# Two-layer graph network in raw Bass: layer norm, first-25-neighbour max aggregation and masked attention, run as one four-stage software pipeline over 128 node tiles

A Trainium2 kernel in raw Bass, reviewed for correctness before it was run.

## The reference

~~~python
import numpy as np
import jax
import jax.numpy as jnp
def _softmax(x, axis=-1):
    return jax.nn.softmax(x, axis=axis)
def _gelu(x):
    return jax.nn.gelu(x, approximate=True)
def _silu(x):
    return jax.nn.silu(x)
def _sigmoid(x):
    return jax.nn.sigmoid(x)
def _layernorm(x, axis=-1, eps=1e-5):
    m = jnp.mean(x, axis=axis, keepdims=True)
    v = jnp.var(x, axis=axis, keepdims=True)
    return (x - m) / jnp.sqrt(v + eps)
def _scatter_add(tgt, idx, src, axis=0):
    return tgt.at[idx].add(src)
def _segment_sum(src, seg, n):
    return jax.ops.segment_sum(src, seg, n)
kernel_name = 'mk_adj_preln_d2_adj_256_de66d6'
def setup_inputs(seed: int = 0):
    np.random.seed(seed)
    _w = jnp.asarray
    def _rec_inputs():
        import jax
        import jax.numpy as jnp
        _gk = jax.random.key(seed)
        x = -0.0005146 + 1 * jax.random.normal(jax.random.fold_in(_gk, 1), (8, 2048, 256), jnp.float32)
        _w = (1.0 + jnp.arange(2048, dtype=jnp.float32)) ** -0.5
        _w = _w / _w.mean()
        _pij = jnp.clip(0.015625 * _w[:, None] * _w[None, :], 0.0, 1.0)
        _a = jax.random.uniform(jax.random.fold_in(_gk, 2), (8, 2048, 2048)) < _pij
        adj = _a.astype(jnp.int32)
        return x, adj
    x, adj = _rec_inputs()
    def _L0_gnn_setup():
        import jax, jax.numpy as jnp
        import numpy as np
        B, N, C, OUT, S = (4, 2048, 256, 256, 25)
        DENSITY = 0.008
        key = jax.random.key(seed)
        kA, kX, kW = jax.random.split(key, 3)
        A = jax.random.bernoulli(kA, DENSITY, (B, N, N)).astype(jnp.int32)
        X = jax.random.normal(kX, (B, N, C), dtype=jnp.float32)
        W = jax.random.normal(kW, (2 * C, OUT), dtype=jnp.float32) * np.float32(1.0 / np.sqrt(2 * C))
        b = jnp.zeros((OUT,), dtype=jnp.float32)
        return {'A': A, 'X': X, 'W': W, 'b': b}
    _L0_gnn_all = _L0_gnn_setup()
    _L0_gnn_in = {k: v for k, v in _L0_gnn_all.items() if k in ('W', 'b', )}
    del _L0_gnn_all
    def _L1_gnn_setup():
        import jax, jax.numpy as jnp
        import numpy as np
        NEG_BIG = -9000000000000000.0
        ALPHA = 0.2
        key = jax.random.key(seed)
        k1, k2, k3, k4 = jax.random.split(key, 4)
        B, N, Fin, Fout = (8, 2048, 256, 256)
        h = jax.random.normal(k1, (B, N, Fin), dtype=jnp.float32)
        adj = jax.random.randint(k2, (B, N, N), 0, 2, dtype=jnp.int32)
        limW = 1.414 * np.sqrt(6.0 / (Fin + Fout))
        W = jax.random.uniform(k3, (Fin, Fout), jnp.float32, -limW, limW)
        lima = 1.414 * np.sqrt(6.0 / (2 * Fout + 1))
        a = jax.random.uniform(k4, (2 * Fout, 1), jnp.float32, -lima, lima)
        return {'h': h, 'adj': adj, 'W': W, 'a': a}
    _L1_gnn_all = _L1_gnn_setup()
    _L1_gnn_in = {k: v for k, v in _L1_gnn_all.items() if k in ('W', 'a', )}
    del _L1_gnn_all
    return {
        "x": x,
        "adj": adj,
        "L0_gnn_W": _L0_gnn_in["W"],
        "L0_gnn_b": _L0_gnn_in["b"],
        "L1_gnn_W": _L1_gnn_in["W"],
        "L1_gnn_a": _L1_gnn_in["a"],
    }
def reference(x, adj, L0_gnn_W, L0_gnn_b, L1_gnn_W, L1_gnn_a):
    import jax
    import jax.numpy as jnp
    def _L0_gnn_ref(A, X, W, b):
        import jax, jax.numpy as jnp
        import numpy as np
        B, N, C, OUT, S = (4, 2048, 256, 256, 25)
        DENSITY = 0.008
        mask = A != 0
        neg_inf = jnp.float32(-jnp.inf)
        pri = -jnp.arange(N, dtype=jnp.float32)
        scores = jnp.where(mask, pri, neg_inf)
        vals, idx = jax.lax.top_k(scores, S)
        valid = vals > neg_inf
        feats = jax.vmap(lambda x, i: x[i])(X, idx)
        feats = jnp.where(valid[..., None], feats, neg_inf)
        agg = feats.max(axis=2)
        degree = mask.sum(axis=-1)
        agg = jnp.where((degree <= S)[..., None], jnp.maximum(agg, 0.0), agg)
        h = jnp.concatenate([X, agg], axis=-1)
        out = jax.nn.relu(jnp.einsum('bnf,fo->bno', h, W) + b)
        return out
    def _L1_gnn_ref(h, adj, W, a):
        import jax, jax.numpy as jnp
        import numpy as np
        NEG_BIG = -9000000000000000.0
        ALPHA = 0.2
        Fout = W.shape[1]
        wh = jnp.einsum('bni,io->bno', h, W)
        a1 = a[:Fout, 0]
        a2 = a[Fout:, 0]
        s1 = wh @ a1
        s2 = wh @ a2
        e = jax.nn.leaky_relu(s1[:, :, None] + s2[:, None, :], negative_slope=ALPHA)
        e = jnp.where(adj > 0, e, NEG_BIG)
        attention = jax.nn.softmax(e, axis=2)
        h_prime = jnp.einsum('bmn,bno->bmo', attention, wh)
        return h_prime
    h = jnp.maximum(_layernorm(x, axis=-1), 0.0)
    x = x + _L0_gnn_ref(adj, h, L0_gnn_W, L0_gnn_b)
    h = jnp.maximum(_layernorm(x, axis=-1), 0.0)
    x = x + _L1_gnn_ref(h, adj, L1_gnn_W, L1_gnn_a)
    return x
_drawn_inputs = setup_inputs
def setup_inputs(seed=0):
    import zlib
    import numpy as np
    out = dict(_drawn_inputs(seed))
    spreads = {'L0_gnn_b': (0.0, 0.1)}
    factors = {}
    for name, (base, spread) in spreads.items():
        noise = np.random.default_rng([zlib.crc32(name.encode()), seed]).standard_normal(out[name].shape)
        drawn = base * np.exp(spread * noise) if base else spread * noise
        out[name] = jnp.asarray(drawn.astype(out[name].dtype))
    for name, factor in factors.items():
        out[name] = (out[name] * factor).astype(out[name].dtype)
    return out
~~~

## The kernel

A first version; none has passed the check yet.

The kernel computes both pre-norm residual layers in one pass over 128 tiles of 128 nodes, with stages for normalising, picking neighbours, updating and attending staggered by 18, 2 and 18 steps. Neighbours are found by four max-8 rounds over fp16 countdown keys, and their rows are gathered from a DRAM table that holds one extra zero row per graph. Attention adds a bf16 off-mask to broadcast scores, exponentiates, transposes on the PE and multiplies by features carrying a ones column, so the softmax sum falls out of the same matmul. Every hand-over between engines is a hand-counted monotone semaphore, and long phases run as `Fori` loops of two steps.

~~~python
from contextlib import ExitStack
import concourse.bass as bass
from concourse import mybir
P = 128
GRAPHS, NODES, CH = 8, 2048, 256
PICKS = 25
TILES_PER_GRAPH = NODES // P
TILES = GRAPHS * TILES_PER_GRAPH
TABLE_ROWS = NODES + 1
ROUNDS = (PICKS + 7) // 8
NORM_LEAD, UPDATE_LAG, ATTEND_LAG = 18, 2, 18
LN_EPS = 1e-5
NEWTON_STEPS = 3
ROOT_GUESS = 0x5F3759DF
LN_OPS = 4 + 3 * NEWTON_STEPS
LEAKY_SLOPE = 0.2
NEG_BIG = -9e15
CHUNKS = NODES // 512
PHASES = [
    (-NORM_LEAD, 2 - NORM_LEAD, "n"),
    (2 - NORM_LEAD, 0, "n"),
    (0, UPDATE_LAG, "np"),
    (UPDATE_LAG, UPDATE_LAG + 2, "npu"),
    (UPDATE_LAG + 2, ATTEND_LAG, "npu"),
    (ATTEND_LAG, ATTEND_LAG + 2, "npua"),
    (ATTEND_LAG + 2, TILES - NORM_LEAD, "npua"),
    (TILES - NORM_LEAD, TILES, "pua"),
    (TILES, TILES + UPDATE_LAG, "ua"),
    (TILES + UPDATE_LAG, TILES + ATTEND_LAG, "a"),
]
def run_steps(eng, body):
    for first, end, stages in PHASES:
        if end - first == 2:
            body(first, 0, stages)
            body(first, 1, stages)
            continue
        with eng.Fori(0, (end - first) // 2) as pair:
            body(pair * 2 + first, 0, stages)
            body(pair * 2 + first, 1, stages)
def wait(eng, sem, count):
    if not isinstance(count, int) or count > 0:
        eng.wait_ge(sem, count)
def graph_layers(nc, x, adj, w0, b0, w1, a1, out):
    fp32, bf16, fp16 = mybir.dt.float32, mybir.dt.bfloat16, mybir.dt.float16
    i32, u32 = mybir.dt.int32, mybir.dt.uint32
    ALU = mybir.AluOpType
    ACT = mybir.ActivationFunctionType
    AX = mybir.AxisListType
    x_rows = x.rearrange("g n c -> (g n) c")
    adj_rows = adj.rearrange("g n m -> (g n) m")
    out_rows = out.rearrange("g n c -> (g n) c")
    table = nc.dram_tensor("table", [GRAPHS * TABLE_ROWS, CH], fp32, kind="Internal").ap()
    x1_rows = nc.dram_tensor("x1_rows", [GRAPHS * NODES, CH], fp32, kind="Internal").ap()
    def tile_rows(rows, tile):
        return rows[bass.ds(tile * P, P), :]
    def table_tile(tile):
        return table[bass.ds(tile * P + tile // TILES_PER_GRAPH, P), :]
    with ExitStack() as ctx:
        def sb(name, shape, dt=fp32):
            return ctx.enter_context(nc.sbuf_tensor(name, shape, dt))
        def ps(name, shape, dt=fp32):
            return ctx.enter_context(nc.psum_tensor(name, shape, dt))
        def sem(name):
            return ctx.enter_context(nc.semaphore(name))
        def sem2(name):
            return [sem(f"{name}{i}") for i in range(2)]
        ident_zero = sb("ident_zero", [P, P])
        ident = sb("ident", [P, P])
        ones = sb("ones", [P, P])
        countdown = sb("countdown", [P, NODES], fp16)
        w0_sb = sb("w0_sb", [P, 4, CH])
        b0_sb = sb("b0_sb", [1, CH])
        w1s = sb("w1s", [P, 2, CH + 1])
        a_bc = sb("a_bc", [P, 2 * CH])
        a_prod = sb("a_prod", [P, CH])
        wa = sb("wa", [P, 4])
        w2_bc = sb("w2_bc", [P, 2, P])
        zero_row = sb("zero_row", [GRAPHS, CH])
        table_base = sb("table_base", [P, GRAPHS])
        table_base_i = sb("table_base_i", [P, GRAPHS], i32)
        x_norm = sb("x_norm", [P, 2, CH])
        h_out = sb("h_out", [P, 2, CH])
        ln_stats = sb("ln_stats", [P, 2, 6])
        ln_mv = sb("ln_mv", [P, 2, 2])
        ln_var = sb("ln_var", [P, 2])
        ln_root = sb("ln_root", [P, 2])
        ln_err = sb("ln_err", [P, 2])
        ln_scale = sb("ln_scale", [P, 2, 2])
        ln_shift = sb("ln_shift", [P, 2, 2])
        adj_pick = sb("adj_pick", [P, NODES], i32)
        keys = sb("keys", [P, 2, NODES], fp16)
        top = sb("top", [P, 8 * ROUNDS], fp16)
        picks = sb("picks", [P, 2, PICKS], u32)
        rows = sb("rows", [P, 2, PICKS * CH])
        x_upd = sb("x_upd", [P, 2, CH])
        h_upd = sb("h_upd", [P, 2, CH])
        agg = sb("agg", [P, CH])
        ha_t = sb("ha_t", [P, 4, P])
        x1 = sb("x1", [P, 2, CH])
        h2 = sb("h2", [P, CH])
        h2_t = sb("h2_t", [P, 2, P])
        wh = sb("wh", [P, 2 * TILES_PER_GRAPH, CH + 1])
        s1 = sb("s1", [P, 2 * TILES_PER_GRAPH])
        s2 = sb("s2", [P, 2 * NODES])
        adj_att = sb("adj_att", [P, NODES], i32)
        off_mask = sb("off_mask", [P, NODES], bf16)
        s2_cur = sb("s2_cur", [P, NODES])
        s2_masked = sb("s2_masked", [P, NODES])
        row_max = sb("row_max", [P, 1])
        s1_cur = sb("s1_cur", [P, 1])
        e = sb("e", [P, NODES])
        e_max = sb("e_max", [P, 1])
        neg_max = sb("neg_max", [P, 1])
        prob_t = sb("prob_t", [P, CHUNKS, 4, P])
        inv_sum = sb("inv_sum", [P, 1])
        x1_att = sb("x1_att", [P, 2, CH])
        result = sb("result", [P, 2, CH])
        ha_ps = ps("ha_ps", [P, 4, P])
        y_ps = ps("y_ps", [P, 512])
        h2_ps = ps("h2_ps", [P, 4, P])
        wh_ps = ps("wh_ps", [P, 512])
        s2_ps = ps("s2_ps", [P, 512])
        pt_ps = [ps(f"pt_ps{i}", [P, 4, P]) for i in range(2)]
        att_ps = ps("att_ps", [P, 512])
        weights_loaded = sem("weights_loaded")
        pool_consts_made = sem("pool_consts_made")
        dve_consts_made = sem("dve_consts_made")
        wa_made = sem("wa_made")
        zero_stored = sem("zero_stored")
        x_norm_loaded, adj_pick_loaded, x_upd_loaded = sem2("x_norm_loaded"), sem("adj_pick_loaded"), sem2("x_upd_loaded")
        h_upd_loaded, adj_att_loaded, x1_att_loaded = sem2("h_upd_loaded"), sem("adj_att_loaded"), sem2("x1_att_loaded")
        rows_loaded = sem2("rows_loaded")
        h_stored, x1_stored, result_stored = sem2("h_stored"), sem2("x1_stored"), sem2("result_stored")
        ln_step_made, ln_shift_made, h_made = sem("ln_step_made"), sem("ln_shift_made"), sem("h_made")
        keys_made, top_made, picks_made = sem("keys_made"), sem("top_made"), sem("picks_made")
        agg_made, ha_ps_made, ha_t_made, y_made = sem("agg_made"), sem("ha_ps_made"), sem("ha_t_made"), sem("y_made")
        x1_made, h2_made = sem("x1_made"), sem("h2_made")
        h2_ps_made, h2_t_made, wh_ps_made = sem("h2_ps_made"), sem("h2_t_made"), sem("wh_ps_made")
        s2_ps_made, s2_made = sem("s2_ps_made"), sem("s2_made")
        s2_cur_made, mask_made, masked_made = sem("s2_cur_made"), sem("mask_made"), sem("masked_made")
        pre_made, e_made, top_pre_made = sem("pre_made"), sem("e_made"), sem("top_pre_made")
        neg_max_made, prob_made = sem("neg_max_made"), sem("prob_made")
        pt_ps_made, pt_made, att_made = sem("pt_ps_made"), sem("pt_made"), sem("att_made")
        inv_made, result_made = sem("inv_made"), sem("result_made")
        block = ctx.enter_context(nc.Block())
        def in_slot(tile, slot):
            return (tile - slot) // 2 + 1
        @block.sync
        def _(sp):
            sp.dma_start(w0_sb[:], w0.rearrange("(k p) o -> p k o", p=P)).then_inc(weights_loaded, 16)
            sp.dma_start(b0_sb[:], b0.rearrange("(a n) -> a n", a=1)).then_inc(weights_loaded, 16)
            sp.dma_start(w1s[:, :, 0:CH], w1.rearrange("(k p) o -> p k o", p=P)).then_inc(weights_loaded, 16)
            sp.dma_start(a_bc[:], a1.rearrange("n a -> a n").broadcast_to([P, 2 * CH])).then_inc(weights_loaded, 16)
            def step(base, slot, stages):
                k = base + slot
                nrm, upd, att = k + NORM_LEAD, k - UPDATE_LAG, k - ATTEND_LAG
                if "a" in stages:
                    wait(sp, mask_made, att)
                    sp.dma_start(adj_att[:], tile_rows(adj_rows, att)).then_inc(adj_att_loaded, 16)
                if "n" in stages:
                    wait(sp, h_made, nrm - 1)
                    sp.dma_start(x_norm[:, slot, :], tile_rows(x_rows, nrm)).then_inc(x_norm_loaded[slot], 16)
                if "p" in stages:
                    wait(sp, keys_made, k)
                    sp.dma_start(adj_pick[:], tile_rows(adj_rows, k)).then_inc(adj_pick_loaded, 16)
                if "u" in stages:
                    wait(sp, x1_made, upd - 1)
                    sp.dma_start(x_upd[:, slot, :], tile_rows(x_rows, upd)).then_inc(x_upd_loaded[slot], 16)
                    wait(sp, ha_ps_made, upd - 1)
                    wait(sp, h_stored[slot], in_slot(upd, slot) * 16)
                    sp.dma_start(h_upd[:, slot, :], table_tile(upd)).then_inc(h_upd_loaded[slot], 16)
                if "a" in stages:
                    wait(sp, result_made, att - 1)
                    wait(sp, x1_stored[slot], in_slot(att, slot) * 16)
                    sp.dma_start(x1_att[:, slot, :], tile_rows(x1_rows, att)).then_inc(x1_att_loaded[slot], 16)
            run_steps(sp, step)
            for stored in (*h_stored, *x1_stored, *result_stored):
                sp.wait_ge(stored, TILES // 2 * 16)
            sp.wait_ge(zero_stored, 16)
        @block.gpsimd
        def _(pool):
            pool.memset(ident_zero[:], 0.0).then_inc(pool_consts_made, 1)
            pool.memset(ones[:], 1.0).then_inc(pool_consts_made, 1)
            pool.memset(zero_row[:], 0.0).then_inc(pool_consts_made, 1)
            pool.iota(s2_masked[:].bitcast(i32), [[-1, NODES]], base=NODES,
                      channel_multiplier=0).then_inc(pool_consts_made, 1)
            pool.iota(table_base_i[:], [[TABLE_ROWS, GRAPHS]], base=NODES,
                      channel_multiplier=0).then_inc(pool_consts_made, 1)
            pool.wait_ge(pool_consts_made, 5)
            pool.affine_select(out=ident[:], in_=ident_zero[:], compare_op=ALU.not_equal, fill=1.0, base=0,
                               pattern=[[-1, P]], channel_multiplier=1).then_inc(pool_consts_made, 1)
            pool.dma_start(table.rearrange("(g r) c -> g r c", r=TABLE_ROWS)[:, NODES, :],
                           zero_row[:]).then_inc(zero_stored, 16)
            pool.wait_ge(zero_stored, 16)
            def step(base, slot, stages):
                k = base + slot
                if "p" in stages:
                    graph = k // TILES_PER_GRAPH
                    for stored in h_stored:
                        pool.wait_ge(stored, (graph + 1) * (TILES_PER_GRAPH // 2 * 16))
                    wait(pool, agg_made, k - 1)
                    pool.wait_ge(picks_made, k + 1)
                    for i in range(PICKS):
                        pool.indirect_dma_start(
                            out=rows[:, slot, i * CH:(i + 1) * CH], out_offset=None, in_=table,
                            in_offset=bass.IndirectOffsetOnAxis(ap=picks[:, slot, i:i + 1], axis=0),
                        ).then_inc(rows_loaded[slot], 16)
            run_steps(pool, step)
        @block.vector
        def _(dve):
            dve.wait_ge(pool_consts_made, 6)
            dve.tensor_copy(countdown[:], s2_masked[:].bitcast(i32)).then_inc(dve_consts_made, 1)
            dve.tensor_copy(table_base[:], table_base_i[:]).then_inc(dve_consts_made, 1)
            dve.memset(wh[:, :, CH:CH + 1], 1.0).then_inc(dve_consts_made, 1)
            dve.wait_ge(weights_loaded, 64)
            for half in range(2):
                for k in range(2):
                    n = 2 * half + k
                    dve.tensor_tensor(a_prod[:], w1s[:, k, 0:CH], a_bc[:, half * CH:(half + 1) * CH],
                                      ALU.mult).then_inc(wa_made, 1)
                    dve.wait_ge(wa_made, 2 * n + 1)
                    dve.tensor_reduce(out=wa[:, n:n + 1], in_=a_prod[:], axis=AX.X, op=ALU.add).then_inc(wa_made, 1)
                    dve.wait_ge(wa_made, 2 * n + 2)
            for k in range(2):
                dve.tensor_copy(w1s[:, k, CH:CH + 1], wa[:, k:k + 1]).then_inc(dve_consts_made, 1)
                dve.tensor_scalar(w2_bc[:, k, :], ones[:], wa[:, 2 + k:3 + k], None,
                                  ALU.mult).then_inc(dve_consts_made, 1)
            dve.wait_ge(dve_consts_made, 7)
            def step(base, slot, stages):
                k = base + slot
                nrm, upd, att = k + NORM_LEAD, k - UPDATE_LAG, k - ATTEND_LAG
                if "a" in stages:
                    dve.wait_ge(adj_att_loaded, (att + 1) * 16)
                    dve.tensor_scalar(off_mask[:], adj_att[:], 0, NEG_BIG, ALU.is_le,
                                      ALU.mult).then_inc(mask_made, 1)
                if "a" in stages:
                    dve.wait_ge(mask_made, att + 1)
                    dve.wait_ge(s2_cur_made, att + 1)
                    wait(dve, pre_made, att)
                    dve.tensor_tensor_reduce(out=s2_masked[:], in0=s2_cur[:], in1=off_mask[:], scale=1.0,
                                             scalar=-3.0e38, op0=ALU.add, op1=ALU.max,
                                             accum_out=row_max[:]).then_inc(masked_made, 1)
                if "u" in stages:
                    dve.wait_ge(rows_loaded[slot], in_slot(upd, slot) * (PICKS * 16))
                    wait(dve, ha_ps_made, upd)
                    dve.tensor_reduce(out=agg[:], in_=rows[:, slot, :].rearrange("p (k c) -> p c k", c=CH),
                                      axis=AX.X, op=ALU.max).then_inc(agg_made, 1)
                if "a" in stages:
                    dve.wait_ge(masked_made, att + 1)
                    dve.wait_ge(pre_made, att + 1)
                    dve.tensor_scalar(e_max[:], row_max[:], s1_cur[:], -1.0, ALU.add,
                                      ALU.mult).then_inc(top_pre_made, 1)
                    dve.scalar_tensor_tensor(e[:], e[:], LEAKY_SLOPE, e[:], ALU.mult, ALU.max).then_inc(e_made, 1)
                    dve.wait_ge(top_pre_made, att + 1)
                    wait(dve, prob_made, att)
                    dve.scalar_tensor_tensor(neg_max[:], e_max[:], LEAKY_SLOPE, e_max[:], ALU.mult,
                                             ALU.min).then_inc(neg_max_made, 1)
                def next_eight(n):
                    dve.max(top[:, 8 * n:8 * n + 8], keys[:, n % 2, :]).then_inc(top_made, 1)
                    dve.wait_ge(top_made, k * (2 * ROUNDS - 1) + 2 * n + 1)
                def drop_eight(n):
                    dve.match_replace(keys[:, 1 - n % 2, :], top[:, 8 * n:8 * n + 8], keys[:, n % 2, :],
                                      0.0).then_inc(top_made, 1)
                    dve.wait_ge(top_made, k * (2 * ROUNDS - 1) + 2 * n + 2)
                if "p" in stages:
                    dve.wait_ge(adj_pick_loaded, (k + 1) * 16)
                    dve.scalar_tensor_tensor(keys[:, 0, :], adj_pick[:], 0, countdown[:], ALU.not_equal,
                                             ALU.mult).then_inc(keys_made, 1)
                    dve.wait_ge(keys_made, k + 1)
                    next_eight(0)
                    drop_eight(0)
                    next_eight(1)
                    drop_eight(1)
                if "u" in stages:
                    dve.wait_ge(y_made, upd + 1)
                    dve.wait_ge(x_upd_loaded[slot], in_slot(upd, slot) * 16)
                    wait(dve, x1_stored[slot], (in_slot(upd, slot) - 1) * 16)
                    dve.scalar_tensor_tensor(x1[:, slot, :], y_ps[:, 0:CH], 0.0, x_upd[:, slot, :], ALU.max,
                                             ALU.add).then_inc(x1_made, 1)
                if "n" in stages or "u" in stages:
                    norm_steps = k + NORM_LEAD
                    ops = [0]
                    def made(instruction):
                        instruction.then_inc(ln_step_made, 1)
                        ops[0] += 1
                        dve.wait_ge(ln_step_made, norm_steps * LN_OPS + ops[0])
                    if "n" in stages:
                        dve.wait_ge(x_norm_loaded[slot], in_slot(nrm, slot) * 16)
                        dve.bn_stats(ln_stats[:, 0, :], x_norm[:, slot, :])
                    if "u" in stages:
                        dve.wait_ge(x1_made, upd + 1)
                        dve.bn_stats(ln_stats[:, 1, :], x1[:, slot, :])
                    c = slice(0 if "n" in stages else 1, 2 if "u" in stages else 1)
                    made(dve.tensor_copy(ln_err[:], ones[:, 0:2]))
                    if "n" in stages:
                        last = dve.bn_aggr(ln_mv[:, 0, :], ln_stats[:, 0, :])
                    if "u" in stages:
                        last = dve.bn_aggr(ln_mv[:, 1, :], ln_stats[:, 1, :])
                    made(last)
                    made(dve.tensor_scalar(ln_var[:, c], ln_mv[:, c, 1], LN_EPS, None, ALU.add))
                    made(dve.tensor_scalar(ln_root[:, c].bitcast(i32), ln_var[:, c].bitcast(i32), -0.5,
                                           float(ROOT_GUESS), ALU.mult, ALU.add))
                    if "n" in stages:
                        wait(dve, h_made, nrm - 1)
                    if "u" in stages:
                        wait(dve, h2_made, upd - 1)
                    for i in range(NEWTON_STEPS):
                        made(dve.tensor_tensor(ln_err[:, c], ln_root[:, c], ln_root[:, c], ALU.mult))
                        made(dve.scalar_tensor_tensor(ln_err[:, c], ln_err[:, c], -0.5, ln_var[:, c], ALU.mult, ALU.mult))
                        to = ln_scale[:, slot, c] if i == NEWTON_STEPS - 1 else ln_root[:, c]
                        made(dve.scalar_tensor_tensor(to, ln_err[:, c], 1.5, ln_root[:, c], ALU.add, ALU.mult))
                    dve.scalar_tensor_tensor(ln_shift[:, slot, c], ln_mv[:, c, 0], -1.0, ln_scale[:, slot, c],
                                             ALU.mult, ALU.mult).then_inc(ln_shift_made, 1)
                if "p" in stages:
                    next_eight(2)
                    drop_eight(2)
                    next_eight(3)
                    dve.tensor_scalar(picks[:, slot, :], top[:, 0:PICKS], -1.0,
                                      table_base[:, bass.ds(k // TILES_PER_GRAPH, 1)], ALU.mult,
                                      ALU.add).then_inc(picks_made, 1)
                if "a" in stages:
                    dve.wait_ge(att_made, att + 1)
                    dve.reciprocal(inv_sum[:], att_ps[:, CH:CH + 1]).then_inc(inv_made, 1)
                    dve.wait_ge(inv_made, att + 1)
                    dve.wait_ge(x1_att_loaded[slot], in_slot(att, slot) * 16)
                    wait(dve, result_stored[slot], (in_slot(att, slot) - 1) * 16)
                    dve.scalar_tensor_tensor(result[:, slot, :], att_ps[:, 0:CH], inv_sum[:], x1_att[:, slot, :],
                                             ALU.mult, ALU.add).then_inc(result_made, 1)
            run_steps(dve, step)
        @block.scalar
        def _(act):
            def step(base, slot, stages):
                k = base + slot
                nrm, upd, att = k + NORM_LEAD, k - UPDATE_LAG, k - ATTEND_LAG
                if "a" in stages:
                    graph = att // TILES_PER_GRAPH
                    act.wait_ge(s2_made, (graph + 1) * TILES_PER_GRAPH)
                    wait(act, neg_max_made, att)
                    act.activation(s1_cur[:], s1[:, bass.ds(att % (2 * TILES_PER_GRAPH), 1)], ACT.Copy)
                    wait(act, masked_made, att)
                    act.activation(s2_cur[:], s2[:, bass.ds(graph % 2 * NODES, NODES)],
                                   ACT.Copy).then_inc(s2_cur_made, 1)
                    act.wait_ge(s2_cur_made, att + 1)
                    act.wait_ge(masked_made, att + 1)
                    wait(act, pt_ps_made, att * CHUNKS)
                    act.activation(e[:], s2_masked[:], ACT.Identity, bias=s1_cur[:]).then_inc(pre_made, 1)
                if "u" in stages:
                    act.wait_ge(ha_ps_made, upd + 1)
                    wait(act, y_made, upd)
                    act.activation(ha_t[:], ha_ps[:], ACT.Copy).then_inc(ha_t_made, 1)
                if "a" in stages:
                    act.wait_ge(neg_max_made, att + 1)
                    act.activation(e[:], e[:], ACT.Exp, bias=neg_max[:]).then_inc(prob_made, 1)
                    for q in range(CHUNKS):
                        act.wait_ge(pt_ps_made, att * CHUNKS + q + 1)
                        if q == 0:
                            wait(act, att_made, att)
                        act.activation(prob_t[:, q, :, :], pt_ps[q % 2][:], ACT.Copy).then_inc(pt_made, 1)
                if "u" in stages:
                    act.wait_ge(ln_shift_made, nrm + 1)
                    wait(act, h2_ps_made, upd)
                    act.activation(h2[:], x1[:, slot, :], ACT.Relu, bias=ln_shift[:, slot, 1:2],
                                   scale=ln_scale[:, slot, 1:2]).then_inc(h2_made, 1)
                    act.dma_start(tile_rows(x1_rows, upd), x1[:, slot, :]).then_inc(x1_stored[slot], 16)
                    act.wait_ge(h2_ps_made, upd + 1)
                    wait(act, s2_ps_made, upd)
                    act.activation(h2_t[:], h2_ps[:, 0:2, :], ACT.Copy).then_inc(h2_t_made, 1)
                    place = upd % (2 * TILES_PER_GRAPH)
                    act.wait_ge(wh_ps_made, upd + 1)
                    act.activation(wh[:, bass.ds(place, 1), 0:CH], wh_ps[:, 0:CH], ACT.Copy)
                    act.activation(s1[:, bass.ds(place, 1)], wh_ps[:, CH:CH + 1], ACT.Copy)
                    act.wait_ge(s2_ps_made, upd + 1)
                    act.activation(s2[:, bass.ds(place * P, P)], s2_ps[:, 0:P], ACT.Copy).then_inc(s2_made, 1)
                if "n" in stages:
                    act.wait_ge(ln_shift_made, nrm + 1)
                    wait(act, h_stored[slot], (in_slot(nrm, slot) - 1) * 16)
                    act.activation(h_out[:, slot, :], x_norm[:, slot, :], ACT.Relu, bias=ln_shift[:, slot, 0:1],
                                   scale=ln_scale[:, slot, 0:1]).then_inc(h_made, 1)
                    act.wait_ge(h_made, nrm + 1)
                    act.dma_start(table_tile(nrm), h_out[:, slot, :]).then_inc(h_stored[slot], 16)
                if "a" in stages:
                    act.wait_ge(result_made, att + 1)
                    act.dma_start(tile_rows(out_rows, att), result[:, slot, :]).then_inc(result_stored[slot], 16)
            run_steps(act, step)
        @block.tensor
        def _(pe):
            pe.wait_ge(pool_consts_made, 6)
            pe.wait_ge(weights_loaded, 64)
            pe.wait_ge(dve_consts_made, 7)
            def step(base, slot, stages):
                k = base + slot
                upd, att = k - UPDATE_LAG, k - ATTEND_LAG
                if "u" in stages:
                    pe.wait_ge(h_upd_loaded[slot], in_slot(upd, slot) * 16)
                    pe.wait_ge(agg_made, upd + 1)
                    wait(pe, ha_t_made, upd)
                    for j in range(4):
                        half = (h_upd[:, slot, :] if j < 2 else agg[:])[:, j % 2 * P:(j % 2 + 1) * P]
                        last = pe.transpose(ha_ps[:, j, :], half, ident[:])
                    last.then_inc(ha_ps_made, 1)
                    pe.wait_ge(ha_t_made, upd + 1)
                    wait(pe, x1_made, upd)
                    for j in range(4):
                        pe.matmul(y_ps[:, 0:CH], ha_t[:, j, :], w0_sb[:, j, :], start=j == 0, stop=False)
                    pe.matmul(y_ps[:, 0:CH], ones[0:1, :], b0_sb[:], start=False, stop=True).then_inc(y_made, 1)
                def transpose_chunk(q):
                    chunk = att * CHUNKS + q
                    wait(pe, pt_made, chunk - 1)
                    for j in range(4):
                        col = (4 * q + j) * P
                        last = pe.transpose(pt_ps[q % 2][:, j, :], e[:, col:col + P], ident[:])
                    last.then_inc(pt_ps_made, 1)
                def multiply_chunk(q):
                    pe.wait_ge(pt_made, att * CHUNKS + q + 1)
                    for j in range(4):
                        node_tile = 4 * q + j
                        last = pe.matmul(att_ps[:, 0:CH + 1], prob_t[:, q, j, :],
                                         wh[:, bass.ds(att // TILES_PER_GRAPH % 2 * TILES_PER_GRAPH + node_tile, 1), :],
                                         start=node_tile == 0, stop=node_tile == TILES_PER_GRAPH - 1)
                    if q == CHUNKS - 1:
                        last.then_inc(att_made, 1)
                if "a" in stages:
                    pe.wait_ge(prob_made, att + 1)
                    transpose_chunk(0)
                    wait(pe, result_made, att)
                    pe.wait_ge(s2_made, (att // TILES_PER_GRAPH + 1) * TILES_PER_GRAPH)
                    for q in range(1, CHUNKS):
                        transpose_chunk(q)
                        multiply_chunk(q - 1)
                    multiply_chunk(CHUNKS - 1)
                if "u" in stages:
                    pe.wait_ge(h2_made, upd + 1)
                    wait(pe, h2_t_made, upd)
                    for j in range(2):
                        last = pe.transpose(h2_ps[:, j, :], h2[:, j * P:(j + 1) * P], ident[:])
                    last.then_inc(h2_ps_made, 1)
                    pe.wait_ge(h2_t_made, upd + 1)
                    wait(pe, s2_made, upd)
                    for j in range(2):
                        last = pe.matmul(wh_ps[:, 0:CH + 1], h2_t[:, j, :], w1s[:, j, :], start=j == 0, stop=j == 1)
                    last.then_inc(wh_ps_made, 1)
                    for j in range(2):
                        last = pe.matmul(s2_ps[:, 0:P], w2_bc[:, j, :], h2_t[:, j, :], start=j == 0, stop=j == 1)
                    last.then_inc(s2_ps_made, 1)
            run_steps(pe, step)
_INS = ["x", "adj", "L0_gnn_W", "L0_gnn_b", "L1_gnn_W", "L1_gnn_a"]
def kernel(**inputs):
    import numpy as np
    import concourse.bacc as bacc
    from concourse.bass_utils import run_bass_kernel_spmd
    nc = bacc.Bacc("TRN2", target_bir_lowering=False, num_devices=1)
    arrays, args = {}, []
    for name in _INS:
        array = np.ascontiguousarray(inputs[name])
        arrays[name] = array
        args.append(nc.dram_tensor(name, array.shape, mybir.dt.from_np(array.dtype), kind="ExternalInput").ap())
    out = nc.dram_tensor("out", (GRAPHS, NODES, CH), mybir.dt.float32, kind="ExternalOutput").ap()
    graph_layers(nc, *args, out)
    ran = run_bass_kernel_spmd(nc, [arrays], core_ids=[0])
    return ran.results[0]["out"]
~~~

## The check

The check is the build for the chip, then a run in the instruction-level simulator with its race detector on. The run must end, and the outputs must be finite and agree with the reference within bounds. The ways it can end:

A. it passes
B. a data race: two accesses to the same memory (SBUF, PSUM or DRAM) that nothing orders, a PSUM bank conflict among them
C. a semaphore race: a wait that different increments can meet, or an increment or clear that is not ordered with a wait and can change what the wait sees
D. deadlock or hang: instructions wait on each other for ever, whether the build finds the cycle, the simulator stops, or the run times out
E. NaN or inf turns up in an output or on the way
F. wrong values: finite, but they differ from the reference by more than the check allows
G. a read of memory that was never written or still holds another tile's data, or an access out of bounds
H. the build refuses the kernel: no space, an operand or instruction that the hardware rules do not allow, or a check of the builder such as low-precision accumulation
I. the chip stops the program with an error

## The review, before the run

**Phases.** The loop lengths are 16, 14, 90, 18 and 16, all even. `nrm`, `upd` and `att` each cover 0..127 exactly once. Every step from -18 to 129 has "n" or "u", so `norm_steps * LN_OPS` has no gap. Each such step makes 4 + 9 = 13 increments of `ln_step_made`, which equals `LN_OPS`. `top_made` grows by 7 per tile, which equals `2 * ROUNDS - 1`.

**Space.** SBUF adds up to about 199,900 bytes per partition, with `rows` 51,200 and `wh` 32,896 the largest. The Trainium skill's SBUF page gives about 208 KiB usable, so it fits. PSUM uses exactly eight banks, one per tensor. About 53 semaphores are used, and the largest count is `rows_loaded` at 64·400 = 25,600.

**PSUM reuse.** Each rewrite waits for the reader:
- `ha_ps` waits on `ha_t_made`.
- `y_ps` waits on `x1_made`.
- `h2_ps` waits on `h2_t_made`.
- `wh_ps` and `s2_ps` wait on `s2_made`.
- `pt_ps` waits on `pt_made >= chunk - 1`.
- `att_ps` waits on `result_made`.

**DMA semaphores.** Every load or store slot has one transfer in flight per semaphore. `rows_loaded[slot]` has 25, but its wait asks for the full 400 per tile. The next batch waits for `agg_made >= k - 1`, which follows that wait.

**SBUF reuse.**
- `picks[slot]` is rewritten only after `rows_loaded` for tile k-2.
- `x1[slot]` is rewritten after `x1_stored`; the earlier ReLU read is ordered through ACT, PE and `y_made`.
- `ln_scale[slot]` waits for `h_made` and `h2_made` of two steps before.
- `wh` holds two graphs. Graph g is last read at step 16g+33. Graph g+2 first overwrites at 16g+34, after `wh_ps_made` from the in-order PE.
- `e` waits for `pt_ps_made >= att * CHUNKS`.

**Instructions without their own increment.** `bn_stats`, the `wh`, `s1` and `s1_cur` copies, and the leaky update of `e` rely on a later increment from the same engine. `e_made` is never waited on, but `neg_max_made` comes from a later DVE instruction. This is sound with in-order completion; the Trainium skill's PSUM page calls these queues strict FIFO.

**Deadlock.** Within step k the chain is:
1. `s2_cur`, masked scores, `pre_made`.
2. `agg`, `ha_ps`, `ha_t`, `y`, `x1` and the norm.
3. Separately, `neg_max`, `Exp`, transposes, copies, `att_made`, `result`.

Each engine's order agrees with it. SP waits only on earlier steps. Pool in step k needs DVE's `agg(k-2)`, which needs gathers from step k-2. No cycle was found.

**Indices.** `table_base` is g·2049 + 2048 and a key is 2048 - j, so a pick is g·2049 + j. Key 0 selects the zero row. Since h is non-negative, that reproduces the degree rule. fp16 holds integers to 2048 exactly. `table_tile` agrees: 128·t + t//16.

**Numerics.** Three Newton steps repair the rounded root guess. `neg_max` equals minus the leaky row maximum because leaky is monotone. Masked entries become about -1.8e15, and `Exp` gives 0. The 257th column of `wh` is set to 1 and never overwritten.

**Uninitialised reads.** The slice `c` restricts norm columns to those written. `s2` is complete before use through `(graph + 1) * TILES_PER_GRAPH`.

**Least trust.** The gather names the whole table, `in_=table`, while ACT stores rows of later graphs unordered with it (`nrm = k + 18`). The rows really read belong to graph g and were awaited through `h_stored`, the zero row through `zero_stored`, so exact address tracking finds no overlap. A detector that charges the gather with the whole tensor would report a race. The strided zero-row store has the same character.

Second is the shape difference in `act.activation(wh[:, bass.ds(place, 1), 0:CH], wh_ps[:, 0:CH], ACT.Copy)`: [128, 1, 256] against [128, 256]. Element counts agree, but a strict builder could refuse it. Less worrying are the fp16 `max` and `match_replace`, and the mixed-dtype DVE operands.

Chances: A 56, B 15, C 3, D 4, E 2, F 7, G 3, H 9, I 1.

Forecast: A.

## The result

The version passed the check.

## Why

The version passed on its first run. No earlier try and no run with a part left out is shown, so the slips below are worked out from the code and not run.

**Attention window.** `ATTEND_LAG` is 18. ACT opens attend step 0 with `act.wait_ge(s2_made, (graph + 1) * TILES_PER_GRAPH)`. Tile 15 is updated at step 17, so the count is reached before step 18. With a lag of 16, ACT would wait at step 16 for increments that only ACT makes, the last of them at step 17, and would stop for ever.

`wh`, `s1` and `s2` hold two graphs. Graph g is last read at step 16g+33, and graph g+2 first overwrites its half at step 16g+34. With a lag of 20 the last tile of graph g would attend at step 16g+35, after the first tile of graph g+2 had replaced part of that half. Among even lags, 18 is the only one that fits.

**Gather after stores.** Pool waits for both slots: `pool.wait_ge(stored, (graph + 1) * (TILES_PER_GRAPH // 2 * 16))`, which is 128 per graph and slot. The lead of 18 lets that happen in time: tile 15 is normalised at step -3. With a lead of 12, tile 15 would be normalised at step 3, but DVE waits earlier, at step 2, on `rows_loaded` for tile 0. Those gathers need tile 15 stored, so the engines would stand still.

**Twenty-five DMAs on one semaphore.** Their order of completion does not matter, because DVE waits for the full `PICKS * 16` per tile. The next batch in the slot, tile k, waits for `agg_made` of tile k-2, the one before it in that slot.

**PSUM.** Eight tensors fill eight banks. The two `pt_ps` banks take turns under `wait(pe, pt_made, chunk - 1)`, which is exactly the copy of chunk - 2. The earlier waits in `multiply_chunk` already imply that count on PE, so this line states the condition but is not the only wait that keeps it.

**Normalisation.** `bn_stats` has no increment. The filler `made(dve.tensor_copy(ln_err[:], ones[:, 0:2]))` follows it, and its wait stands before `bn_aggr`. It is also one of the 13 operations counted in `LN_OPS`; dropping it without changing the 4 would leave the waits one increment short per step.

**Slots and first trips.** Lead and lags are even, so `slot` means the same parity for `nrm`, `k`, `upd` and `att`. The two-step phases are unrolled, so counts of zero or less are plain integers that `wait` skips.

**Values.** `countdown` runs from 2048 to 1, exact in fp16. A key of zero maps to the zero row, which matches the degree rule because h is never negative. Three Newton steps mend the rounded root guess. `neg_max` is the negative of the leaky row maximum, so the largest exponent is about zero.

**Not settled.** The pass shows that no race was reported between the gather, which names all of `table`, and ACT's stores to later graphs. It does not show whether the detector follows the rows really read or treats such gathers in another way. The margin of the numerical agreement is not shown either.

## On a chip

No run on a chip is shown, so timing and the accuracy of `Exp` there stay open. Several results, such as the copies into `wh` and `s1_cur`, carry no increment of their own and lean on a later instruction's increment on the same engine; the simulator accepted this, and on silicon it depends on each engine completing its instructions in order, which no run shown here tests. The Trainium skill's VectorE page also warns of a trn2 deadlock under dense semaphore increments from several engines; this kernel makes many such increments, and the check does not settle whether they are dense enough to matter.

## The review in hindsight

The forecast was right. What decided it was the tile arithmetic: "Graph g is last read at step 16g+33. Graph g+2 first overwrites at 16g+34", together with the per-step counts of 13 and 7 and the list of a reader's wait for each PSUM bank. Those are places where such a pipeline can break, and each was found to hold.

Its two main doubts, the gather over the whole `table` and the [128, 1, 256] against [128, 256] copy, both went through. The first was argued from the rows really read, which was the sound argument.

There is one small flaw. The review lists "the leaky update of `e`" among instructions without their own increment, but the line ends in `.then_inc(e_made, 1)`; what is true is that nothing waits on `e_made`. It also credits `bn_stats` to a later increment without naming the filler copy that supplies it. Its deadlock section could have gone further: it found no cycle but did not show how tight the lags are.

## What to carry to other kernels

In a software pipeline with fixed lags, work out for each ring the step of the last read and the step of the first overwrite, and for each wait the step that makes its last increment; a lag can be bounded from both sides. Check that lags keep slot parity and that negative counts on the first trips are skipped and never reach a run-time loop. When many DMAs in flight together share one semaphore, accept only a wait for their full sum, with any later DMA on it issued behind a wait for that sum, since intermediate values do not tell which bytes have landed.
